# A change to a kernel

A Trainium2 kernel in raw Bass. Each change is traced through the code before it is run; then its result is given, and at the end why.

## The inputs

From the reference program:

~~~python
kernel_name = 'mk_perceiver_d1_seqx_r4_7b4057'
~~~

The reference program's inputs, by name, type and shape:

~~~text
x: float32 [32, 64, 512]
ctx_2048: float32 [32, 256, 512]
L0_xattn_wq: float32 [512, 512]
L0_xattn_bq: float32 [512]
L0_xattn_wkv: float32 [1024, 512]
L0_xattn_bkv: float32 [1024]
L0_xattn_wp: float32 [512, 512]
L0_xattn_bp: float32 [512]
L0_attn_norm_w: float32 [512]
L0_attn_in_proj_w: float32 [2048, 512]
L0_attn_conv_w: float32 [1024, 1, 4]
L0_attn_conv_b: float32 [1024]
L0_attn_x_proj_w: float32 [33, 1024]
L0_attn_dt_w: float32 [1024, 1]
L0_attn_dt_b: float32 [1024]
L0_attn_A_log: float32 [1024, 16]
L0_attn_D_param: float32 [1024]
L0_attn_out_proj_w: float32 [512, 1024]
L0_ffn_w1: float32 [2048, 512]
L0_ffn_g1: float32 [512]
L0_ffn_w2: float32 [2048, 512]
L0_ffn_g2: float32 [512]
L0_ffn_w3: float32 [512, 2048]
L0_ffn_g3: float32 [2048]
~~~

## The kernel

This version passes the check below. Parts that the changes do not touch are left out, as marked.

~~~python
from contextlib import ExitStack
import concourse.bass as bass
from concourse import mybir
F32 = mybir.dt.float32
BF16 = mybir.dt.bfloat16
F32R = mybir.dt.float32r
ALU = mybir.AluOpType
ACT = mybir.ActivationFunctionType
AX = mybir.AxisListType
P = 128
D = 512
B, L, LC = 32, 64, 256
NT = B * L
H, DH = 16, 32
DI = 1024
NS = 16
KC = 4
# ... lines 18 to 20 left out
BU = P // L
# ... lines 22 to 32 left out
        self.before, self.per = self.base + self.n, per
# ... lines 34 to 64 left out
def xattn(nc, io, c, xres, statsout, w):
    with ExitStack() as ctx:
        def sb(name, shape, dt=F32):
            return ctx.enter_context(nc.sbuf_tensor(name, shape, dt))
        def sem(name):
            return ctx.enter_context(nc.semaphore(name))
# ... lines 71 to 92 left out
        qblk = [sb(f"qblk{p}", [P, DC, BU, 4, L]) for p in range(2)]
        stats = sb("stats", [P, U, 6])
        mv = sb("mv", [P, U, 2])
# ... lines 96 to 115 left out
        psT = ctx.enter_context(nc.psum_tensor("psT", [P, 512], F32))
# ... lines 117 to 142 left out
        def _(sp):
            xs = io["x"].rearrange("(u p) d -> p u d", p=P)
            wkv = io["wkvT"].rearrange("(c p) k -> p c k", p=P)
            def load_first(p):
                sp.dma_start(ctx_raw[p], io["ctxT"][p]).then_inc(ctx_in[p], 16)
            load_first(0)
            sp.dma_start(wkv_raw[:, :, 0:D], wkv[:, :, 0:D]).then_inc(wk_in, 16)
            sp.dma_start(cols[:], io["qk_bias"]).then_inc(cols_in, 16)
            for n, name in enumerate(("wq", "wp")):
                sp.dma_start(wnat[n], io[name].rearrange("(c p) k -> p c k", p=P)).then_inc(wnat_in, 16)
            sp.dma_start(wkv_raw[:, :, D:2 * D], wkv[:, :, D:2 * D]).then_inc(wv_in, 16)
            for i in range(4):
                sp.dma_start(xres[:, 4 * i:4 * i + 4, :], xs[:, 4 * i:4 * i + 4, :]).then_inc(x_in[i], 16)
            sp.dma_start(bvB[:], io["bv"].partition_broadcast(P)).then_inc(vec_in, 16)
            sp.dma_start(bpB[:], io["bp"].partition_broadcast(P)).then_inc(vec_in, 16)
            load_first(1)
            sp.wait_ge(wint_made, 2)
            load_mamba(sp, io, w)
            def load(u, p):
                sp.wait_ge(kv_done, (u - 1) * BLK)
                sp.dma_start(ctx_raw[p], io["ctxT"][bass.ds(u, 1)].rearrange("a p c t -> (a p) c t")).then_inc(ctx_in[p], 16)
            with sp.Fori(1, U // 2) as i:
                for p in range(2):
                    load(2 * i + p, p)
            sp.wait_ge(kv_done, U * BLK)
            load_win(sp, io, w)
        @block.gpsimd
        def _(pool):
            def split_ctx(u, p):
                if not (type(u) is int and u < 2):
# ... lines 173 to 177 left out
                pool.tensor_tensor(ctx_lo[p].bitcast(F32R), ctx_raw[p], ctx_hi[p], ALU.subtract).then_inc(ctx_split, 1)
# ... lines 179 to 186 left out
            def spread_q(u, p, second):
                pool.wait_ge(ctx_split, min(u + 2, U) if type(u) is int else u + 2)
# ... lines 189 to 210 left out
        def _(dve):
# ... lines 212 to 214 left out
            def split_wkv(n):
                dve.wait_ge(wkv_hi_made, n + 1)
                part = slice(n * D, n * D + D)
                dve.tensor_tensor(wkv_lo[:, :, part].bitcast(F32R), wkv_raw[:, :, part], wkv_hi[:, :, part],
                                  ALU.subtract).then_inc(wkv_split, 1)
# ... lines 220 to 225 left out
            for n in range(2):
                for k in range(DC):
                    w = wnat[n][:, k, :]
                    link(dve.tensor_scalar(w, w, winv[:, n, k:k + 1], ROUND, ALU.mult, ALU.add))
                link(dve.tensor_scalar(wnat[n], wnat[n], ROUND + 127.0, ROUND - 127.0, ALU.min, ALU.max))
                dve.tensor_scalar(wint[n][:], wnat[n], ROUND, None, ALU.subtract).then_inc(wint_made, 1)
# ... lines 232 to 240 left out
            def statistics(units):
                for u in units:
                    if u % 4 == 0:
                        dve.wait_ge(x_in[u // 4], 16)
                    ins = dve.bn_stats(stats[:, u, :], xres[:, u, :])
                link(ins)
                for u in units:
                    ins = dve.bn_aggr(mv[:, u, :], stats[:, u, :])
                link(ins)
                v = slice(units.start, units.stop)
                dve.tensor_scalar(veps[:, v], mv[:, v, 1], 1e-5, None, ALU.add).then_inc(veps_made, 1)
# ... lines 252 to 254 left out
            def quantise(row, scratch_max, s, inv, out):
# ... lines 256 to 258 left out
                link(dve.tensor_scalar(row[:], row[:], inv[:, 0:1], ROUND, ALU.mult, ALU.add))
                link(dve.tensor_scalar(row[:], row[:], ROUND + 127.0, ROUND - 127.0, ALU.min, ALU.max))
                return dve.tensor_scalar(out[:], row[:], ROUND, None, ALU.subtract)
            def prepare(u, first=False):
                link(dve.tensor_scalar(xn[:], xres[:, bass.ds(u, 1), :].rearrange("p a d -> p (a d)"),
                                       mv[:, bass.ds(u, 1), 0], rstd[:, bass.ds(u, 1)], ALU.subtract, ALU.mult))
# ... lines 265 to 268 left out
            def queries(u, first=False):
# ... lines 270 to 277 left out
                dve.tensor_tensor(qT[:], qT[:], bqs[:].unsqueeze(2).to_broadcast([P, DC, P]), ALU.add).then_inc(qT_made, 1)
            def maxima(u, i):
                dve.wait_ge(s_done, u * BLK + i + 1)
                if not (type(u) is int and u * BLK + i < 2):
# ... lines 282 to 284 left out
            def evacuate(u, b):
                dve.wait_ge(o_done, u * BLK + (b + 1) * DC)
                for hp in range(2):
                    r, e = slice(L * hp, L * hp + L), hp * (DH + 1)
                    ins = dve.reciprocal(rden[r, b], o_pairs[r, :, :, e + DH])
                link(ins)
                on_v = on[b * L:(b + 1) * L, :].rearrange("t (k q g e) -> t k q g e", k=2, q=DC, g=2)
                for hp in range(2):
                    r, e = slice(L * hp, L * hp + L), hp * (DH + 1)
                    for k in range(2):
                        ins = dve.tensor_tensor(on_v[:, k, :, hp, :], o_pairs[r, k, :, e:e + DH],
                                                rden[r, b, k, :].unsqueeze(2).to_broadcast([L, DC, DH]), ALU.mult)
                ins.then_inc(on_made, 1)
            def normalise(u):
                dve.wait_ge(on_made, 2 * u + 2)
                link(dve.tensor_tensor(on[:], on[:], bvB[:], ALU.add))
                quantise(on, omax, so, iso, oint).then_inc(oint_made, 1)
            def residual(u):
# ... lines 303 to 305 left out
                link(dve.tensor_tensor(proj[:], proj[:], bpB[:], ALU.add))
                xu = xres[:, bass.ds(u, 1), :].rearrange("p a d -> p (a d)")
                link(dve.tensor_tensor(xu, xu, proj[:], ALU.add))
                dve.sem_inc(dve_turns, 1)
                dve.bn_stats(statsout[:, bass.ds(u, 1), :].rearrange("p a d -> p (a d)"), xu)
# ... lines 311 to 344 left out
        def _(act):
            def wkv_high(n):
                act.wait_ge((wk_in, wv_in)[n], 16)
                part = slice(n * D, n * D + D)
                act.copy(wkv_hi[:, :, part].bitcast(F32R), wkv_raw[:, :, part]).then_inc(wkv_hi_made, 1)
            def weights_out(n, k):
                act.wait_ge(w_turned, n * DC + k + 1)
                act.copy(wT[n][:, :, k * P:(k + 1) * P], psMb).then_inc(wT_made, 1)
            def kv_out(u, k, p, first=False):
# ... lines 354 to 358 left out
                else:
                    ins = act.copy(val[p][:, k - DC, :, 0:DH], psK[:, k % 2, :].rearrange("p (h e) -> p h e", e=DH))
                ins.then_inc(kv_made, 1)
            def xintT_out(u):
                act.wait_ge(xint_turned, u + 1)
                act.copy(xintT[:], psMb).then_inc(xintT_made, 1)
            def sx_out(u, first=False):
# ... lines 366 to 368 left out
                act.copy(sxB[:], psM[:, 0:P]).then_inc(sxB_made, 1)
            def ointT_out(u):
                act.wait_ge(oint_turned, u + 1)
                act.copy(ointT[:], psMb).then_inc(ointT_made, 1)
            def exps(u, i):
                n = u * BLK + i
                act.wait_ge(max_made, n + 1)
                if not (type(n) is int and n < 2):
                    act.wait_ge(p_turned, n - 1)
                for j in range(2):
                    ins = act.activation(prob[:, i % 2, j, :], psS[:, i % 2, j * LC:(j + 1) * LC], ACT.Exp,
                                         bias=nmax[:, i % 2, j:j + 1])
                ins.then_inc(exp_made, 1)
            def probT_out(u, i):
                n = u * BLK + i
                act.wait_ge(p_turned, n + 1)
                if not (type(n) is int and n < 2):
                    act.wait_ge(o_done, n - 1)
                act.copy(probT[:, i % 2].rearrange("p k t -> p (k t)"), psT[:]).then_inc(probT_made, 1)
            def unit(u, p, before=True, after=True):
                for i in range(BLK):
# ... lines 390 to 393 left out
                    if after:
                        kv_out(u + 1, i, 1 - p, first=type(u) is int and u == 0)
# ... lines 396 to 414 left out
            act.copy(swpB[:], psM[:]).then_inc(wT_made, 1)
# ... lines 416 to 425 left out
        def _(pe):
# ... lines 427 to 439 left out
            def turn_x(u, first=False):
                pe.wait_ge(xint_made, u + 1)
                if not first:
                    pe.wait_ge(qT_made, u)
                    if not (type(u) is int and u < 3):
# ... lines 445 to 478 left out
            def scores(u, i, p):
# ... lines 480 to 484 left out
                if not (type(n) is int and n < 2):
# ... lines 486 to 491 left out
            def turn_p(u, i):
                n = u * BLK + i
                pe.wait_ge(exp_made, n + 1)
                if not (type(n) is int and n < 1):
# ... lines 496 to 526 left out
            def unit(u, p, before=True, after=True):
                zero = type(u) is int and u == 0
# ... lines 529 to 560 left out
                    turn_weights(n // DC, n % DC)
                project_kv(0, DC + k, 0, True)
            spread_swp()
            turn_x(0, True)
            spread_sx(0, False)
            project_q(0)
            for k in range(AHEAD):
                project_kv(1, k, 1)
            scores(0, 0, 0)
            unit(0, 0, before=False)
            with pe.Fori(0, U // 2 - 1) as i:
                for p in range(2):
                    unit(2 * i + 1 + p, 1 - p)
            unit(U - 1, 1, after=False)
            values(U - 1, BLK - 1, 1)
            pe.wait_ge(out_read, U - 1 + 1)
            turn_o(U - 1)
            project_o(U - 1)
TG = 2 * P
BG = TG // L
NG = NT // TG
EC = DI // P
NQ = 4
SLOTS = EC * NS // NQ
XSLOT = [6, 10, 11, 12, 13, 14, 15, 16]
ZSLOT = [5, 17, 18, 19, 20, 24, 27, 30]
# ... lines 587 to 594 stand in the diff
EARLY = 2
DRIVES = [0, 4 * EARLY, 4 * EARLY + 8]
HALF = [slice(0, EARLY), slice(EARLY, EC)]
TILES = [t[1:] for t in sorted([(t, "x", k) for k, t in enumerate(XSLOT)] + [(t, "z", k) for k, t in enumerate(ZSLOT)])]
PLACE = {tile: n % 4 for n, tile in enumerate(TILES)}
BEFORE = {tile: (TILES[n - 4], n < 4) for n, tile in enumerate(TILES)}
def mamba_tensors(nc, ctx, win_at, win):
    def sb(name, shape, dt=F32):
        return ctx.enter_context(nc.sbuf_tensor(name, shape, dt))
    w = {
        "win_at": win_at, "win": win, "wout": sb("woutT", [P, EC, D]), "xproj": sb("xprojT", [P, EC, 2 * NS + 1]),
        "alog": sb("alog", [P, EC, NS]), "vec": sb("vec", [P, DC + EC * (KC + 4)]),
    }
    w["in"] = ctx.enter_context(nc.semaphore("mamba_weights_in"))
    return w
def load_win(sp, io, w):
    sp.dma_start(w["win"][:], io["win"].rearrange("(c p) k -> p c k", p=P)).then_inc(w["in"], 16)
def load_mamba(sp, io, w):
    for name in ("wout", "xproj"):
        sp.dma_start(w[name][:], io[name].rearrange("(c p) k -> p c k", p=P)).then_inc(w["in"], 16)
    sp.dma_start(w["alog"][:], io["alog"].rearrange("(c p) k -> p c k", p=P)).then_inc(w["in"], 16)
    sp.dma_start(w["vec"][:], io["vec"]).then_inc(w["in"], 16)
def mamba(nc, io, c, xres, statsin, statsout, w, w1_in):
    with ExitStack() as ctx:
        def sb(name, shape, dt=F32):
            return ctx.enter_context(nc.sbuf_tensor(name, shape, dt))
        def sem(name):
            return ctx.enter_context(nc.semaphore(name))
        vec = w["vec"]
        normw = vec[:, 0:DC]
        tap = vec[:, DC:DC + EC * KC].rearrange("p (c k) -> p c k", k=KC)
        conv_b, dt_w, dt_b, skip = (vec[:, DC + EC * (KC + n):DC + EC * (KC + n + 1)] for n in range(4))
        decay = sb("decay", [P, EC, NS])
        st = sb("ln_small", [P, 6, U])
        veps, rstd, rms, rr, gain, shift = (st[:, n, :] for n in range(6))
        mv = sb("mv_mamba", [P, U, 2])
        yr = sb("yr", [P, 2, D])
        xnT = sb("xnT", [P, DC, TG])
        xpad = sb("xpad", [P, 2, BG, L + KC - 1])
        cv = sb("cv", [P, 4, TG])
        thx, thz = sb("thx", [P, 2, TG]), sb("thz", [P, 2, TG])
# ... lines 636 to 645 stand in the diff
        psP = ctx.enter_context(nc.psum_tensor("psP", [P, 4, 512], F32))
        psT = ctx.enter_context(nc.psum_tensor("psT2", [P, 512], F32))
        psX = psT
        psO = ctx.enter_context(nc.psum_tensor("psO2", [P, 512], F32))
        dchain, achain, dve_turns = sem("dve_chain2"), sem("act_chain2"), sem("dve_turns2")
        sums_made, powers_made, zeros_made, aexp_made, ready = (sem(n) for n in (
            "sums_made", "powers_made", "zeros_made", "aexp_made", "ready"))
        yr_made, y_turned, xnT_made = sem("yr_made"), sem("y_turned"), sem("xnT_made")
        xt_done, zt_done, xp_done, ns_done, out_done = (sem(n) for n in (
            "xt_done", "zt_done", "xp_done", "ns_done", "out2_done"))
        xpad_made, xth_made, zth_made, xss_made, soft_made, dA_made = (sem(n) for n in (
            "xpad_made", "xth_made", "zth_made", "xss_made", "soft_made", "dA_made"))
        conv_made, u_made, zs_made, zraw_made, dt_made, scan_made, hc_made, gate_made, out_read = (sem(n) for n in (
            "conv_made", "u_made", "zs_made", "zraw_made", "dt_made", "scan_made", "hc_made", "gate_made", "out2_read"))
        du_made, dbu_made = sem("du_made"), sem("dbu_made")
        ssm_out, dtrow_in, turns = sem("ssm_out"), sem("dtrow_in"), sem("turns")
        bc_in = [sem(f"bc_in{q}") for q in range(4)]
        block = ctx.enter_context(nc.Block())
        @block.sync
        def _(sp):
            def wait(s, value):
                sp.wait_ge(s, value)
                sp.sem_inc(turns, 1)
            def rows(g, first=False):
                wait(xss_made, g + 1)
# ... lines 671 to 681 stand in the diff
                        wait(hc_made, last)
                        wait(dbu_made, last)
                    for n in range(2):
                        r = n * NS + q * NQ
                        sp.dma_start(bc[:, n, q * NQ:(q + 1) * NQ, :], ssm[r:r + NQ, :].partition_broadcast(P)).then_inc(bc_in[q], 16)
            rows(0, True)
            with sp.Fori(1, NG) as g:
                rows(g)
            sp.wait_ge(xt_done, EC * NG)
            sp.wait_ge(zt_done, EC * NG)
            sp.dma_start(w["win"][:], io["w1"].rearrange("(c p) k -> p c k", p=P)).then_inc(w1_in, 16)
        @block.gpsimd
        def _(pool):
            pool.memset(dA[:, :, :, :, 0:1], 0.0).then_inc(zeros_made, 1)
            pool.memset(xpad[:, :, :, 0:KC - 1], 0.0).then_inc(zeros_made, 1)
            pool.wait_ge(sums_made, 1)
            pool.tensor_tensor(rstd, veps, c["mhalf"][:, 0:U], ALU.pow).then_inc(powers_made, 1)
            pool.wait_ge(sums_made, 2)
            pool.tensor_tensor(rr, rms, c["mhalf"][:, 0:U], ALU.pow).then_inc(powers_made, 1)
            def drive(g, s, p):
                q = s % 4
                if s in DRIVES:
                    pool.wait_ge(du_made, len(DRIVES) * g + 1 + DRIVES.index(s))
                if s < 4:
                    pool.wait_ge(bc_in[q], 32 * g + 32)
                if not (type(g) is int and g == 0 and s < 4):
                    pool.wait_ge(ns_done, SLOTS * g + s - 3)
                pool.tensor_tensor(hs[:, s % 4], duT[:, s // 4, :].unsqueeze(1).to_broadcast([P, NQ, TG]),
                                   bc[:, 0, q * NQ:(q + 1) * NQ, :], ALU.mult).then_inc(dbu_made, 1)
            def inputs(g, part, p):
                r = slice(DRIVES[part] // 4, (DRIVES + [SLOTS])[part + 1] // 4)
                pool.wait_ge(dt_made, 2 * g + min(part, 1) + 1)
                pool.wait_ge(u_made, EC * (g + 1))
                pool.tensor_tensor(duT[:, r, :], dtT[:, r, :], uT[p][:, r, :], ALU.mult).then_inc(du_made, 1)
            def group(g, p, after=True):
                for s in range(SLOTS):
                    if s == 7:
                        inputs(g, 1, p)
                    if s == 12:
                        inputs(g, 2, p)
                    drive(g, s, p)
                if after:
                    inputs(g + 1, 0, 1 - p)
            inputs(0, 0, 0)
            group(0, 0)
            with pool.Fori(0, NG // 2 - 1) as i:
                for p in (1, 0):
                    group(2 * i + 2 - p, p)
            group(NG - 1, 1, after=False)
        @block.vector
        def _(dve):
            ch = Chain(dve, dchain)
            link = ch.link
            dve.wait_ge(w["in"], 80)
            for u in range(U):
                ins = dve.bn_aggr(mv[:, u, :], statsin[:, u, :])
            link(ins)
            link(dve.tensor_scalar(veps, mv[:, :, 1], 1e-5, None, ALU.add))
            dve.sem_inc(sums_made, 1)
            dve.tensor_scalar(vec[:, DC:DC + EC * (KC + 1)], vec[:, DC:DC + EC * (KC + 1)], 0.5, None, ALU.mult)
            dve.wait_ge(aexp_made, 1)
            dve.tensor_scalar(decay[:], decay[:], -1.0, None, ALU.mult).then_inc(ready, 1)
            dve.wait_ge(powers_made, 1)
            link(dve.tensor_tensor(rms, rstd, rstd, ALU.mult))
            link(dve.tensor_tensor(rms, rms, mv[:, :, 1], ALU.mult))
            link(dve.tensor_scalar(rms, rms, 1e-5, None, ALU.add))
            dve.sem_inc(sums_made, 1)
            link(dve.tensor_scalar(gain, rstd, 1.0, None, ALU.add))
            link(dve.tensor_tensor(shift, rstd, mv[:, :, 0], ALU.mult))
# ... lines 751 to 767 stand in the diff
                for t in range(KC - 1):
                    ins = dve.scalar_tensor_tensor(acc, xpad[:, k % 2, :, t:t + L], tap[:, k, t:t + 1], acc, ALU.mult, ALU.add)
                    if t < KC - 2:
                        link(ins)
                ins.then_inc(conv_made, 1)
            def finish_u(g, k, p, first=False):
                dve.wait_ge(xth_made, EC * g + k + 1)
                if k == 0 and not first:
                    dve.wait_ge(out_done, 2 * (g - 1))
                dve.scalar_tensor_tensor(uT[p][:, k, :], thx[:, k % 2, :], 1.0, cv[:, k % 4, :], ALU.add, ALU.mult).then_inc(u_made, 1)
            def finish_z(g, k):
                dve.wait_ge(zth_made, EC * g + k + 1)
                if not (type(g) is int and g == 0):
                    dve.wait_ge(gate_made, EC * (g - 1) + k + 1)
                dve.scalar_tensor_tensor(zs[:, k, :], thz[:, k % 2, :], 1.0, psP[:, PLACE["z", k], 0:TG], ALU.add, ALU.mult).then_inc(zs_made, 1)
# ... lines 783 to 789 stand in the diff
                dve.wait_ge(soft_made, 2 * g + half + 1)
                dve.scalar_tensor_tensor(dtT[:, r, :], dtT[:, r, :], 0.0, duT[:, r, :], ALU.max, ALU.add).then_inc(dt_made, 1)
            def scan(g, s):
                n = SLOTS * g + s + 1
# ... lines 794 to 800 stand in the diff
                dve.wait_ge(scan_made, SLOTS * g + s + 1)
                dve.tensor_tensor(hs[:, s % 4], hs[:, s % 4], bc[:, 1, q * NQ:(q + 1) * NQ, :], ALU.mult).then_inc(hc_made, 1)
            def gate(g, k, p):
                dve.wait_ge(ns_done, SLOTS * g + 4 * (k + 1))
                u = uT[p][:, k, :]
                link(dve.scalar_tensor_tensor(u, u, skip[:, k:k + 1], psY[:, k % 2, 0:TG], ALU.mult, ALU.add))
                dve.scalar_tensor_tensor(u, u, 0.5, zs[:, k, :], ALU.mult, ALU.mult).then_inc(gate_made, 1)
            def residual(g, a):
                dve.wait_ge(out_done, 2 * g + a + 1)
                v = bass.ds(2 * g + a, 1)
                x = xres[:, v, :].rearrange("p a d -> p (a d)")
                dve.tensor_tensor(x, x, psO[:], ALU.add).then_inc(out_read, 1)
                dve.wait_ge(out_read, 2 * g + a + 1)
                dve.sem_inc(dve_turns, 1)
# ... lines 815 to 824 stand in the diff
                    finish_u(g, XSLOT.index(s - LAG - 3), p, first)
                if s - LAG - 1 in ZSLOT:
                    finish_z(g, ZSLOT.index(s - LAG - 1))
                if s in (DSLOT, SLOTS):
                    dt_raw(g, s // SLOTS)
                if s in (DSLOT + 4, SLOTS + 4):
                    softplus(g, s // SLOTS)
            def group(g, p, before=True, after=True):
                for s in range(SLOTS):
                    if s < SLOTS - 1:
                        scan(g, s + 1)
                    elif after:
                        scan(g + 1, 0)
                    read_out(g, s)
                    if s == 1 and before:
                        gate(g - 1, EC - 1, 1 - p)
                    if s > 1 and s % 4 == 1:
                        gate(g, s // 4 - 1, p)
                    prepare(g, s + SLOTS, p)
                    if before and s in RSLOT:
                        residual(g - 1, RSLOT.index(s))
                    if after:
                        prepare(g + 1, s, 1 - p)
            prepare(0, 0, 0)
            for k in range(DC):
                ins = dve.tensor_scalar(w["win"][:, k, :], w["win"][:, k, :], normw[:, k:k + 1], None, ALU.mult)
            ins.then_inc(ready, 1)
            dve.wait_ge(ready, 2)
            for s in range(1, SLOTS):
                prepare(0, s, 0)
            scan(0, 0)
            group(0, 0, before=False)
            with dve.Fori(0, NG // 2 - 1) as i:
                ch.enter(i, 2 * 24)
                for p in (1, 0):
                    group(2 * i + 2 - p, p)
            ch.leave(NG // 2 - 1)
            group(NG - 1, 1, after=False)
            gate(NG - 1, EC - 1, 1)
            residual(NG - 1, 0)
            residual(NG - 1, 1)
        @block.scalar
        def _(act):
            ch = Chain(act, achain)
            act.wait_ge(w["in"], 80)
            act.activation(decay[:], w["alog"][:], ACT.Exp).then_inc(aexp_made, 1)
            act.wait_ge(zeros_made, 2)
            act.wait_ge(ready, 1)
# ... lines 873 to 885 stand in the diff
                if part == 0:
                    act.wait_ge(zraw_made, 2 * g + half + 1)
                    if not (type(g) is int and g == 0):
                        act.wait_ge(dbu_made, SLOTS * g - (1 - half) * 4 * (EC - EARLY))
                    ch.link(act.activation(duT[:, r, :], dtT[:, r, :], ACT.Abs))
                if part == 1:
                    ch.link(act.activation(duT[:, r, :], duT[:, r, :], ACT.Exp, scale=-1.0))
                if part == 2:
                    act.activation(duT[:, r, :], duT[:, r, :], ACT.Ln, bias=1.0).then_inc(soft_made, 1)
            def prepare(g, s, p):
                zero = type(g) is int and g == 0
                t = s - LAG
                if t in TSLOT:
                    a = TSLOT.index(t)
                    if a == 0 and not zero:
                        act.wait_ge(zt_done, EC * g)
                    act.wait_ge(y_turned, 2 * g + a + 1)
                    act.copy(xnT[:, :, a * P:(a + 1) * P], psT[:].rearrange("p (c t) -> p c t", c=DC)).then_inc(xnT_made, 1)
                if t in XSLOT:
                    k = XSLOT.index(t)
                    act.wait_ge(xt_done, EC * g + k + 1)
                    if k > 1 or not zero:
                        act.wait_ge(conv_made, EC * g + k - 1)
                    if k > 3 or not zero:
                        act.wait_ge(u_made, EC * g + k - 3)
                    src = psP[:, PLACE["x", k], 0:TG]
                    act.copy(xpad[:, k % 2, :, KC - 1:], src.rearrange("p (b t) -> p b t", b=BG))
                    act.activation(cv[:, k % 4, :], src, ACT.Identity, bias=conv_b[:, k:k + 1],
                                   scale=tap[:, k, KC - 1:KC]).then_inc(xpad_made, 1)
                if t - 2 in XSLOT:
                    k = XSLOT.index(t - 2)
                    act.wait_ge(conv_made, EC * g + k + 1)
                    if k > 1 or not zero:
                        act.wait_ge(u_made, EC * g + k - 1)
                    act.activation(thx[:, k % 2, :], cv[:, k % 4, :], ACT.Tanh).then_inc(xth_made, 1)
                if t in ZSLOT:
                    k = ZSLOT.index(t)
                    act.wait_ge(zt_done, EC * g + k + 1)
                    if k > 1 or not zero:
                        act.wait_ge(zs_made, EC * g + k - 1)
                    act.activation(thz[:, k % 2, :], psP[:, PLACE["z", k], 0:TG], ACT.Tanh, scale=0.5).then_inc(zth_made, 1)
                if t == SSLOT:
# ... lines 928 to 934 stand in the diff
            def group(g, p, after=True):
                for s in range(SLOTS):
                    if s < SLOTS - 1:
                        decays(g, s + 1, p)
                    elif after:
                        decays(g + 1, 0, 1 - p)
                    prepare(g, s + SLOTS, p)
                    if after:
                        prepare(g + 1, s, 1 - p)
            for s in range(SLOTS):
                prepare(0, s, 0)
            decays(0, 0, 0)
            group(0, 0)
            with act.Fori(0, NG // 2 - 1) as i:
                ch.enter(i, 2 * 4)
                for p in (1, 0):
                    group(2 * i + 2 - p, p)
            ch.leave(NG // 2 - 1)
            group(NG - 1, 1, after=False)
        @block.tensor
        def _(pe):
            def add_states(g, s):
                pe.wait_ge(hc_made, SLOTS * g + s + 1)
                k = s // 4
                if s % 4 == 0 and not (type(g) is int and g == 0 and k < 2):
                    pe.wait_ge(gate_made, EC * g + k - 1)
                for n in range(NQ):
                    ins = pe.matmul(psY[:, k % 2, 0:TG], c["ident"][:], hs[:, s % 4, n, :],
                                    start=(s % 4 == 0 and n == 0), stop=(s % 4 == 3 and n == NQ - 1))
                ins.then_inc(ns_done, 1)
            def project_out(g, a, part, p):
                if part == 0:
                    pe.wait_ge(gate_made, EC * (g + 1))
                    if not (type(g) is int and g == 0 and a == 0):
# ... lines 969 to 974 left out
            def prepare(g, s, p):
                zero = type(g) is int and g == 0
                if s in TSLOT:
                    a = TSLOT.index(s)
                    pe.wait_ge(yr_made, 2 * g + a + 1)
                    if a:
                        pe.wait_ge(xnT_made, 2 * g + a)
                    elif not zero:
                        pe.wait_ge(xss_made, g)
                    for m in range(DC):
                        ins = pe.transpose(psT[:, m * P:(m + 1) * P], yr[:, a, m * P:(m + 1) * P], c["ident"][:])
                    ins.then_inc(y_turned, 1)
                for kind, slots, done in (("x", XSLOT, xt_done), ("z", ZSLOT, zt_done)):
                    if s in slots:
                        k = slots.index(s)
# ... lines 990 to 994 left out
                        for m in range(DC):
                            r = (k if kind == "x" else EC + k) * P
                            ins = pe.matmul(psP[:, PLACE[kind, k], 0:TG], w["win"][:, m, r:r + P], xnT[:, m, :],
                                            start=(m == 0), stop=(m == DC - 1))
                        ins.then_inc(done, 1)
                if s == SSLOT:
                    pe.wait_ge(u_made, EC * (g + 1))
                    if not zero:
                        pe.wait_ge(xss_made, g)
                    for k in range(EC):
                        ins = pe.matmul(psX[0:2 * NS + 1, 0:TG], w["xproj"][:, k, :], uT[p][:, k, :],
                                        start=(k == 0), stop=(k == EC - 1))
                    ins.then_inc(xp_done, 1)
            def group(g, p, before=True, after=True):
                for s in range(SLOTS):
                    if before and s in OSLOT:
                        project_out(g - 1, OSLOT.index(s) // 3, OSLOT.index(s) % 3, 1 - p)
# ... lines 1012 to 1014 left out
            for s in range(SLOTS):
# ... lines 1016 to 1031 left out
def ffn_weights(nc, io, c, wb, coef, first, w1_in, statsin, mv, st, gains):
    with ExitStack() as ctx:
        def sb(name, shape, dt=F32):
            return ctx.enter_context(nc.sbuf_tensor(name, shape, dt))
        def sem(name):
            return ctx.enter_context(nc.semaphore(name))
# ... lines 1038 to 1046 left out
        veps, rstd, rms, rr = (st[:, n, :] for n in range(4))
# ... lines 1048 to 1051 left out
        with nc.Block() as block:
            @block.gpsimd
            def _(pool):
# ... lines 1055 to 1057 left out
                pool.tensor_tensor(rr, rms, c["mhalf"][:, 0:U], ALU.pow).then_inc(powers_made, 1)
            @block.sync
            def _(sp):
                for j, n in ((1, DC), (2, HK)):
                    sp.dma_start(raw[j].rearrange("p (c k) -> p c k", c=n),
                                 io[f"w{j + 1}"].rearrange("(c p) k -> p c k", p=P)).then_inc(w_in[j], 16)
                for t, name in ((gB[0], "g1"), (gB[1], "g2"), (g3B, "g3")):
                    sp.dma_start(t[:], io[name].partition_broadcast(P)).then_inc(g_in, 16)
            @block.vector
            def _(dve):
                link = Chain(dve, chain).link
                def integers(j, part):
                    dve.wait_ge(tanh_made, 2 * j + part + 1)
                    dve.tensor_scalar(flat[j][:, halves[part]], raw[j][:, halves[part]], ROUND, ROUND, ALU.add, ALU.subtract)
                for j in range(3):
                    dve.wait_ge(w_in[j], 16)
                    dve.tensor_reduce(sums[:, j:j + 1], raw[j][:, 0:VSHARE], AX.X, ALU.add, apply_absolute_value=True).then_inc(summed, 1)
# ... lines 1075 to 1077 left out
                    link(dve.tensor_scalar(inv[:, j:j + 1], mean[:, j:j + 1], EPS_W, None, ALU.add))
                    dve.reciprocal(inv[:, j:j + 1], inv[:, j:j + 1]).then_inc(mean_made, 1)
                    if j == 0:
                        for u in range(U):
                            ins = dve.bn_aggr(mv[:, u, :], statsin[:, u, :])
                        link(ins)
                        dve.tensor_scalar(veps, mv[:, :, 1], 1e-5, None, ALU.add).then_inc(sums_made, 1)
                        dve.wait_ge(powers_made, 1)
                        link(dve.tensor_tensor(rms, rstd, rstd, ALU.mult))
                        link(dve.tensor_tensor(rms, rms, mv[:, :, 1], ALU.mult))
                        dve.tensor_scalar(rms, rms, 1e-8, None, ALU.add).then_inc(sums_made, 1)
# ... lines 1089 to 1092 left out
                dve.tensor_tensor(rr, rr, rstd, ALU.mult)
# ... lines 1094 to 1096 left out
                link(dve.tensor_tensor(lns[:, 0, :], lns[:, 0, :], lns[:, 1, :], ALU.subtract))
# ... lines 1098 to 1111 left out
            def _(act):
                for j in range(3):
# ... lines 1114 to 1116 left out
                    for half in halves:
                        act.activation(raw[j][:, half], raw[j][:, half], ACT.Tanh, scale=inv[:, j:j + 1]).then_inc(tanh_made, 1)
                act.activation(lns[:, 0, :], mean[:], ACT.Ln, bias=1.0).then_inc(ln_made, 1)
                act.activation(lns[:, 1, :], mean[:], ACT.Ln, bias=1.0, scale=-1.0).then_inc(ln_made, 1)
def ffn(nc, io, c, xres, mv, st, wb, coef, gains):
    with ExitStack() as ctx:
        def sb(name, shape, dt=F32):
            return ctx.enter_context(nc.sbuf_tensor(name, shape, dt))
        def sem(name):
            return ctx.enter_context(nc.semaphore(name))
        rounder = c["rounder"]
        gB, g3B, g_in = gains
        rr = st[:, 3, :]
        yr = sb("yr3", [P, D])
# ... lines 1131 to 1142 left out
        psT = ctx.enter_context(nc.psum_tensor("psT3", [P, 3, 512], F32))
# ... lines 1144 to 1147 left out
        yr_made, ga1_made, ga2_made, isa_made, aint_made, aclip_made, a_turned, aT_made = (sem(n) for n in (
# ... lines 1149 to 1156 left out
        def _(sp):
            out = io["out"].rearrange("(u p) d -> u p d", p=P)
            with sp.Fori(0, U) as u:
                sp.wait_ge(row_made, u + 1)
                sp.dma_start(out[bass.ds(u, 1)].rearrange("a p d -> (a p) d"), row[:]).then_inc(stored, 16)
            sp.wait_ge(stored, 16 * U)
        @block.gpsimd
        def _(pool):
            pool.wait_ge(g_in, 48)
            def gained(u, first=False):
                pool.wait_ge(yr_made, u + 1)
                if not first:
                    pool.wait_ge(aint_made, 2 * u)
                pool.tensor_tensor(ga[:, 1, :], yr[:], gB[1][:], ALU.mult).then_inc(ga2_made, 1)
# ... lines 1171 to 1189 left out
        def _(dve):
# ... lines 1191 to 1193 left out
            def prepare(u, first=False):
                if not first:
                    dve.wait_ge(ga2_made, u)
                v = bass.ds(u, 1)
                dve.tensor_scalar(yr[:], xres[:, v, :].rearrange("p a d -> p (a d)"), mv[:, v, 0], rr[:, v],
                                  ALU.subtract, ALU.mult).then_inc(yr_made, 1)
                dve.wait_ge(yr_made, u + 1)
                if not first:
                    dve.wait_ge(aint_made, 2 * u - 1)
                link(dve.tensor_tensor(ga[:, 0, :], yr[:], gB[0][:], ALU.mult))
# ... lines 1204 to 1219 left out
            def hidden_slice(u, s, first=False):
# ... lines 1221 to 1226 left out
                link(dve.scalar_tensor_tensor(h, th[:, s % 2, :], 1.0, psG[:, s % 2, :], ALU.add, ALU.mult))
# ... lines 1228 to 1233 left out
            def mean_square(u):
                dve.wait_ge(sq_made, HC * (u + 1))
                link(dve.tensor_reduce(sq[:], ssq[:], AX.X, ALU.add))
                dve.tensor_scalar(sq[:], sq[:], 1.0 / F, 1e-8, ALU.mult, ALU.add).then_inc(sq_summed, 1)
# ... lines 1238 to 1248 left out
            def output_scale(u):
                if not (type(u) is int and u == 0):
                    dve.wait_ge(row_made, u)
                link(dve.tensor_scalar(k3[:, 0:1], sh[:], coef[:, 2:3], None, ALU.mult))
            def output(u, first=False):
# ... lines 1254 to 1256 left out
                dve.scalar_tensor_tensor(row[:], psD[:], k3[:, 0:1],
                                         xres[:, bass.ds(u, 1), :].rearrange("p a d -> p (a d)"),
                                         ALU.mult, ALU.add).then_inc(row_made, 1)
            def unit(u, n=2, ahead=True, after=True):
# ... lines 1261 to 1263 left out
                if n == 2:
                    output(u - 2, type(u) is int and u == 2)
# ... lines 1266 to 1305 left out
        def _(act):
            def inputs_out(u, first=False):
# ... lines 1308 to 1310 left out
                for j in range(2):
                    act.activation(qa[:, j, :], ga[:, j, :], ACT.Identity, bias=rounder[:, 0:1], scale=isa[:, j:j + 1]).then_inc(aint_made, 1)
# ... lines 1313 to 1316 left out
            def gates(u, s, first=False):
# ... lines 1318 to 1322 left out
                act.activation(th[:, s % 2, :], psG[:, s % 2, :], ACT.Tanh, scale=kk[:, 0:1]).then_inc(th_made, 1)
            def squares(u, s):
                act.wait_ge(h_made, HC * u + s + 1)
                if not (type(u) is int and u == 0 and s == 0):
                    act.wait_ge(sq_made, HC * u + s)
                if s == 0 and not (type(u) is int and u == 0):
                    act.wait_ge(sq_summed, u)
                act.activation(junk[:], hh[:, s % 2, :], ACT.Square, accum_out=ssq[:, s:s + 1]).then_inc(sq_made, 1)
            def hidden_out(u, first=False):
# ... lines 1332 to 1334 left out
                act.activation(qh[:], hg[:], ACT.Identity, bias=rounder[:, 0:1], scale=ish[:, 0:1]).then_inc(hint_made, 1)
            def hidden_turned(u, s):
                act.wait_ge(h_turned, HC * u + s + 1)
                if not (type(u) is int and u == 0):
# ... lines 1339 to 1341 left out
            def unit(u, before=True, after=True, first=False):
                gates(u, 1, first)
                if before:
                    hidden_out(u - 1, type(u) is int and u == 1)
# ... lines 1346 to 1376 left out
        def _(pe):
            def turn_inputs(u):
                for j in range(2):
                    pe.wait_ge(aclip_made, 2 * u + j + 1)
                    if type(u) is int and 0 < u < 3:
                        pe.wait_ge(aT_made, 2 * u - 1 + j)
                    elif not (type(u) is int and u == 0):
# ... lines 1384 to 1397 left out
            def turn_hidden(u, s):
                if s == 0:
                    pe.wait_ge(hclip_made, u + 1)
                if s == 0 and not (type(u) is int and u == 0):
# ... lines 1402 to 1404 left out
                elif s and type(u) is int and u >= U - 2:
# ... lines 1406 to 1411 left out
            def contract(u, s):
                pe.wait_ge(hT_made, HC * u + s + 1)
                if s == 0 and not (type(u) is int and u == 0):
# ... lines 1415 to 1449 left out
def program(nc, io, phases=3):
    with ExitStack() as ctx:
        xres = ctx.enter_context(nc.sbuf_tensor("xres", [P, U, D], F32))
# ... lines 1453 to 1458 left out
        with ExitStack() as mctx:
            w = mamba_tensors(nc, mctx, win_at, win)
            xattn(nc, io, c, xres, stats1, w)
            mamba(nc, io, c, xres, stats1, stats2, w, w1_in)
        wb = [ctx.enter_context(nc.sbuf_tensor(f"w{j}b", [P, n, F * DC // n], BF16)) for j, n in enumerate((DC, DC, HK))]
        coef = ctx.enter_context(nc.sbuf_tensor("coef", [P, 3], F32))
        mv = ctx.enter_context(nc.sbuf_tensor("mv_ffn", [P, U, 2], F32))
        st = ctx.enter_context(nc.sbuf_tensor("ln_small3", [P, 4, U], F32))
        gains = ([ctx.enter_context(nc.sbuf_tensor(f"g{n}B", [P, D], F32)) for n in (1, 2)],
                 ctx.enter_context(nc.sbuf_tensor("g3B", [P, F], F32)), ctx.enter_context(nc.semaphore("g_in")))
        ffn_weights(nc, io, c, wb, coef, win, w1_in, stats2, mv, st, gains)
        ffn(nc, io, c, xres, mv, st, wb, coef, gains)
def kernel(**inputs):
# ... lines 1472 to 1503 left out
    return r.results[0]["out_x"].reshape(B, L, D)
~~~

## The check

Each version is built for the chip and then run in the instruction-level simulator with its race detector on. The run must end, and the outputs must be finite and agree with the reference within bounds. A version can fail by a data race, a semaphore race, a deadlock, NaN or inf, wrong values, a read of memory that it has not written, or a refusal by the build. The simulator fills memory that was never written with NaN and refuses most reads of bytes that still belong to an earlier tile.

## Change 1, to the kernel above

~~~diff
--- before.py
+++ after.py
@@ -587,8 +587,6 @@
 TSLOT = [1, 2]
 SSLOT = 22
 DSLOT = 25
-NSLOT = [0, 1]
-ASLOT = [7, 10]
 OSLOT = [2, 3, 4, 7, 8, 9]
 RSLOT = [6, 11]
 LAG = 2
@@ -636,10 +634,10 @@
         uT = [sb(f"uT{p}", [P, EC, TG]) for p in range(2)]
         zs = sb("zs", [P, EC, TG])
         dtT, duT = sb("dtT", [P, EC, TG]), sb("duT", [P, EC, TG])
-        xss = sb("xss", [2 * NS + 1, TG])
-        dtrow = sb("dtrow", [P, TG])
+        xss = yr[0:2 * NS + 1, 0, 0:TG]
+        dtrow = yr[:, 1, 0:TG]
         bc = sb("bc", [P, 2, NS, TG])
-        dA = sb("dA", [P, 2, NQ, BG, L])
+        dA = sb("dA", [P, 4, NQ, BG, L])
         hs = sb("hs", [P, 4, NQ, TG])
         ssm = nc.dram_tensor("ssm_rows", (2 * NS + 1, TG), F32, kind="Internal").ap()
         psY = ctx.enter_context(nc.psum_tensor("psY", [P, 2, 512], F32))
@@ -671,11 +669,11 @@
                 if not first:
                     for q in range(4):
                         wait(bc_in[q], 32 * g)
-                sp.dma_start(ssm, xss[:]).then_inc(ssm_out, 16)
+                sp.dma_start(ssm, xss).then_inc(ssm_out, 16)
                 wait(ssm_out, 16 * g + 16)
                 if not first:
                     wait(zraw_made, 2 * g)
-                sp.dma_start(dtrow[:], ssm[2 * NS].partition_broadcast(P)).then_inc(dtrow_in, 16)
+                sp.dma_start(dtrow, ssm[2 * NS].partition_broadcast(P)).then_inc(dtrow_in, 16)
                 for q in range(4):
                     if not first:
                         last = SLOTS * g - 4 + q + 1
@@ -751,17 +749,15 @@
             dve.wait_ge(powers_made, 2)
             link(dve.tensor_tensor(rr, rr, rstd, ALU.mult))
             dve.wait_ge(zeros_made, 2)
-            def norm(g, a, first=False):
-                if a == 0 and not first:
+            def norm(g, first=False):
+                if not first:
                     dve.wait_ge(y_turned, 2 * g)
-                v = bass.ds(2 * g + a, 1)
-                dve.tensor_scalar(yr[:, a, :], xres[:, v, :].rearrange("p a d -> p (a d)"), mv[:, v, 0], rr[:, v],
-                                  ALU.subtract, ALU.mult).then_inc(yr_made, 1)
-            def add_norm(g, a):
-                dve.wait_ge(yr_made, 2 * g + a + 1)
-                v = bass.ds(2 * g + a, 1)
-                x = xres[:, v, :].rearrange("p a d -> p (a d)")
-                dve.tensor_scalar(x, x, gain[:, v], shift[:, v], ALU.mult, ALU.subtract)
+                    dve.wait_ge(zraw_made, 2 * g)
+                for a in range(2):
+                    x = xres[:, bass.ds(2 * g + a, 1), :].rearrange("p a d -> p (a d)")
+                    v = bass.ds(2 * g + a, 1)
+                    dve.tensor_scalar(yr[:, a, :], x, mv[:, v, 0], rr[:, v], ALU.subtract, ALU.mult).then_inc(yr_made, 1)
+                    dve.tensor_scalar(x, x, gain[:, v], shift[:, v], ALU.mult, ALU.subtract)
             def convolve(g, k):
                 dve.wait_ge(xpad_made, EC * g + k + 1)
                 acc = cv[:, k % 4, :].rearrange("p (b t) -> p b t", b=BG)
@@ -783,7 +779,7 @@
             def dt_raw(g, half):
                 dve.wait_ge(dtrow_in, 16 * g + 16)
                 for k in range(EC)[HALF[half]]:
-                    ins = dve.tensor_scalar(dtT[:, k, :], dtrow[:], dt_w[:, k:k + 1], dt_b[:, k:k + 1], ALU.mult, ALU.add)
+                    ins = dve.tensor_scalar(dtT[:, k, :], dtrow, dt_w[:, k:k + 1], dt_b[:, k:k + 1], ALU.mult, ALU.add)
                 ins.then_inc(zraw_made, 1)
             def softplus(g, half):
                 r = HALF[half]
@@ -794,7 +790,7 @@
                 dve.wait_ge(dA_made, n)
                 dve.wait_ge(dbu_made, n)
                 h = hs[:, s % 4].rearrange("p n t -> p (n t)")
-                dve.tensor_tensor_scan(h, dA[:, s % 2].rearrange("p n b t -> p (n b t)"), h, 0.0,
+                dve.tensor_tensor_scan(h, dA[:, s % 4].rearrange("p n b t -> p (n b t)"), h, 0.0,
                                        ALU.mult, ALU.add).then_inc(scan_made, 1)
             def read_out(g, s):
                 q = s % 4
@@ -815,10 +811,8 @@
                 dve.bn_stats(statsout[:, v, :].rearrange("p a d -> p (a d)"), x)
             def prepare(g, s, p):
                 first = type(g) is int and g < 2
-                if s in NSLOT:
-                    norm(g, NSLOT.index(s), type(g) is int and g == 0)
-                if s in ASLOT:
-                    add_norm(g, ASLOT.index(s))
+                if s == 0:
+                    norm(g, type(g) is int and g == 0)
                 if s - LAG - 1 in XSLOT:
                     convolve(g, XSLOT.index(s - LAG - 1))
                 if s - LAG - 3 in XSLOT:
@@ -873,13 +867,13 @@
             def decays(g, s, p):
                 if s in (0, 4 * EARLY):
                     act.wait_ge(dt_made, 2 * g + 1 + s // (4 * EARLY))
-                if not (type(g) is int and g == 0 and s < 2):
-                    act.wait_ge(scan_made, SLOTS * g + s - 1)
+                if not (type(g) is int and g == 0 and s < 4):
+                    act.wait_ge(scan_made, SLOTS * g + s - 3)
                 k = s // 4
                 d = dtT[:, k, :].rearrange("p (b t) -> p b t", b=BG)[:, :, 1:L]
                 for n in range(NQ):
                     m = s % 4 * NQ + n
-                    ins = act.activation(dA[:, s % 2, n, :, 1:L], d, ACT.Exp, scale=decay[:, k, m:m + 1])
+                    ins = act.activation(dA[:, s % 4, n, :, 1:L], d, ACT.Exp, scale=decay[:, k, m:m + 1])
                 ins.then_inc(dA_made, 1)
             def soften(g, half, part):
                 r = HALF[half]
@@ -928,7 +922,7 @@
                     act.wait_ge(xp_done, g + 1)
                     if not zero:
                         act.wait_ge(ssm_out, 16 * g)
-                    act.copy(xss[:], psX[0:2 * NS + 1, 0:TG]).then_inc(xss_made, 1)
+                    act.copy(xss, psX[0:2 * NS + 1, 0:TG]).then_inc(xss_made, 1)
                 for half, start in enumerate((DSLOT + 1, SLOTS + 1)):
                     if 0 <= s - start < 3:
                         soften(g, half, s - start)
~~~

### Trace

1. The diff, hunk by hunk.
 - `NSLOT` and `ASLOT` go.
 - `xss` and `dtrow` become views of `yr`: `yr[0:33, 0, 0:256]` and `yr[:, 1, 0:256]`. `dA` goes from 2 to 4 slots.
 - The two DMAs take the views without `[:]`.
 - `norm` does both halves and the in-place update of `xres`, adds a wait on `zraw_made`, and `add_norm` with its `yr_made` wait goes.
 - `dt_raw` and the `xss` copy take the views.
 - `scan` and `decays` index `s % 4`; the `decays` wait becomes `SLOTS * g + s - 3`.
 - `prepare` calls `norm` at s == 0 only.

2. Space, in bytes per partition. SLOTS = 8·16/4 = 32, TG = 256, BG = 4. xres 32768, win 32768, wout 16384, xproj 1056, alog 512, vec 272, decay 512, ln_small 384, mv 128, yr 4096, xnT 4096, xpad 2144, cv 4096, thx and thz 4096, uT 16384, zs 8192, dtT and duT 16384, bc 32768, dA 16384, hs 16384 sum to 209808. Two stats tensors add 768 (210576) and a float32 ident about 512 (211088). The usable figure on the SBUF page of the Trainium skill is about 208 KiB, or 212992. About 1900 bytes remain for the other constants, whose lines are left out. The printed part fits; the total cannot be completed.

3. The `dA` ring. Slot s%4 was last read by scan s−4, the (32g+s−3)th increment of `scan_made`. At g=0, s=4 the wait is 1, the scan of slot 0. At g=1, s=0 it is 29, scan 28 of group 0, which used slot 0. At g=7, s=31 it is 252, scan 27 of that group. `if not (type(g) is int and g == 0 and s < 4)` exempts only first uses. `pool.memset(dA[:, :, :, :, 0:1], 0.0)` covers all four slots, and ACT and DVE wait `zeros_made` 2. The ring is right.

4. Can deeper decays let `dt_raw` overwrite `dtT` under an ACT read? At s=25 of group g, `dt_raw(g+1, 0)` writes k 0 and 1. `scan(g, 26)` already waited for `dA_made` 32g+27, so decays for k < 2 are over. Half 1 comes at s=0 of the next group, after `scan(g+1, 1)`, whose wait covers all decays of group g. ACT's order of instructions is unchanged and its wait is looser, so no new cycle arises there.

5. `xss` over `yr[:, 0]`. ACT writes it at s=24, having waited `y_turned` 2g+1 and 2g+2 at s=3 and 4, so PE has finished reading both halves of `yr`. The DMA reads it after `xss_made` g+1. The next `norm(g+1)` writes the same bytes: DVE has waited `dtrow_in` 16g+16, and sync issued that DMA only after `wait(ssm_out, 16 * g + 16)`. The read of `xss` is over by then.

6. `dtrow` over `yr[:, 1]`. The DMA writes after `xss_made` g+1, which follows the `y_turned` waits, so the old `yr` half is free. Its readers are the two `dt_raw` calls on DVE. `norm(g+1)` comes after `dt_raw(g, 1)`, because `prepare(g, s + SLOTS, p)` precedes `prepare(g + 1, s, 1 - p)`. The added `dve.wait_ge(zraw_made, 2 * g)` waits for both halves of the preceding group. For g+1 = 1 it asks 2, which halves 0 and 1 of group 0 supply. The new alias is closed even against DVE's own reads.

7. Operands: fp32 SBUF views starting at partition 0, with whole free steps. ACT copies PSUM to 33 partitions, and the DMA broadcast writes 128 partitions of 256 elements. These are legal.

8. The removed block. `add_norm` held `dve.wait_ge(yr_made, 2 * g + a + 1)` before writing x in place. That wait ordered the write after the read of the same x by `norm`. In the new loop, `dve.tensor_scalar(yr[:, a, :], x, ...)` reads `xres[:, 2g+a, :]`, and the next Vector instruction, `dve.tensor_scalar(x, x, gain...)`, writes those 512 columns. The first increments `yr_made`, but nothing on DVE waits for it. Trip g=0, a=0: the pair is issued back to back, with no link or wait between them; a=1 is the same for unit 1.

9. Does the queue order suffice? The Vector page of the Trainium skill describes a drain between ops, but says it is a start-to-start gap and not a visibility fence, and that a next op which is not held starts earlier. Both ops read and write partitions from 0, so nothing there holds the second. The hazard the page measures is read-after-write; for write-after-read on one engine it gives no number. In-order streaming would probably keep the values right on silicon, but that is not an ordering by semaphore.

10. How does the kernel treat the same pattern elsewhere? `gate` reads `zs` on DVE and `finish_z` writes it on DVE after `dve.wait_ge(gate_made, EC * (g - 1) + k + 1)`, a wait for DVE's own increment. `output_scale` writes `k3` after `dve.wait_ge(row_made, u)`, again DVE's own read. The new `zraw_made` wait in step 6 is a third. So read-then-overwrite within DVE is ordered by a semaphore throughout, except at the new pair, where the old wait was dropped.

11. Other effects of moving the update of x to s=0: `residual(g, a)` is much later, behind `out_done`, and no other engine reads `xres` in this block. `gain` and `shift` are linked before. The half a=1 of `yr` is written one slot earlier, and `y_turned` 2g covers the old read of both halves.

12. Weighing. The buffer sharing and the ring close by their waits. The open place is the unwaited overwrite of `xres` in `norm`, met in the first call `prepare(0, 0, 0)`, on every schedule. Under a detector that asks for a semaphore between overlapping Vector instructions, it is a data race. The remaining chance is that the detector takes same-engine write-after-read as ordered, in which case the version should pass; the tight space is a lesser risk. The forecast is a data race on `xres`.

Verdict before the run: it fails with a data race (chance of passing: 30 in 100).

### Result

The version passed the check.

## Why change 1 passed

A near version deadlocked:

~~~text
DeadlockException: Deadlock detected!
simulate(): machine quiescent with 24 timeline(s) still parked — deadlock:
  core 0 I-2493: parked on SemWait { wait: SyncWait { sync_type: semaphore, id: 171, ant_name: Some("xss_made"), wait_mode: sem_ge_imm, wait_value: Some(1), wait_reg: None }, receive_overhead_ns: 0 }
  core 0 I-2581: parked on SemWait { wait: SyncWait { sync_type: semaphore, id: 178, ant_name: Some("dt_made"), wait_mode: sem_ge_imm, wait_value: Some(1), wait_reg: None }, receive_overhead_ns: 8 }
[cut]
~~~

From that version to this one (the hunks that bear on the fault; 7 others are left out):

~~~diff
--- before.py
+++ after.py
@@ -588,6 +588,4 @@
 SSLOT = 22
 DSLOT = 25
-NSLOT = [0, 0]
-ASLOT = [7, 10]
 OSLOT = [2, 3, 4, 7, 8, 9]
 RSLOT = [6, 11]
@@ -752,15 +750,13 @@
             link(dve.tensor_tensor(rr, rr, rstd, ALU.mult))
             dve.wait_ge(zeros_made, 2)
-            def norm(g, a, first=False):
-                if a == 0 and not first:
+            def norm(g, first=False):
+                if not first:
                     dve.wait_ge(y_turned, 2 * g)
-                v = bass.ds(2 * g + a, 1)
-                dve.tensor_scalar(yr[:, a, :], xres[:, v, :].rearrange("p a d -> p (a d)"), mv[:, v, 0], rr[:, v],
-                                  ALU.subtract, ALU.mult).then_inc(yr_made, 1)
-            def add_norm(g, a):
-                dve.wait_ge(yr_made, 2 * g + a + 1)
-                v = bass.ds(2 * g + a, 1)
-                x = xres[:, v, :].rearrange("p a d -> p (a d)")
-                dve.tensor_scalar(x, x, gain[:, v], shift[:, v], ALU.mult, ALU.subtract)
+                    dve.wait_ge(zraw_made, 2 * g)
+                for a in range(2):
+                    x = xres[:, bass.ds(2 * g + a, 1), :].rearrange("p a d -> p (a d)")
+                    v = bass.ds(2 * g + a, 1)
+                    dve.tensor_scalar(yr[:, a, :], x, mv[:, v, 0], rr[:, v], ALU.subtract, ALU.mult).then_inc(yr_made, 1)
+                    dve.tensor_scalar(x, x, gain[:, v], shift[:, v], ALU.mult, ALU.subtract)
             def convolve(g, k):
                 dve.wait_ge(xpad_made, EC * g + k + 1)
@@ -816,8 +812,6 @@
             def prepare(g, s, p):
                 first = type(g) is int and g < 2
-                if s in NSLOT:
-                    norm(g, NSLOT.index(s), type(g) is int and g == 0)
-                if s in ASLOT:
-                    add_norm(g, ASLOT.index(s))
+                if s == 0:
+                    norm(g, type(g) is int and g == 0)
                 if s - LAG - 1 in XSLOT:
                     convolve(g, XSLOT.index(s - LAG - 1))
~~~

The change fuses both halves of a group's normalisation into one call at `s == 0`. Each group must add two to `yr_made`, because PE waits `pe.wait_ge(yr_made, 2 * g + a + 1)`. The line that keeps this right is `for a in range(2):`, with `.then_inc(yr_made, 1)` inside.

The near version has `NSLOT = [0, 0]` and calls `norm(g, NSLOT.index(s), ...)`. `index(0)` always returns 0, so half 1 is never written. For group 0 `yr_made` stops at 1, and PE waits for 2. ACT then lacks `y_turned` 2, so no projection, `xss` or dt follows. The message fits: a wait on `xss_made` 1 (sync) and one on `dt_made` 1 (likely Pool, in `inputs(0, 0, 0)`).

The aliases hold through `y_turned` before the ACT copy, and through `dtrow_in` and `zraw_made` before the next `norm`. The `dA` ring holds through `SLOTS * g + s - 3`.

The unwaited read and overwrite of `x` are consecutive on one Vector queue. This run's pass shows that the detector does not report this pair. The Trainium skill calls that queue strict FIFO and measures stale reads only for read-after-write; the chip's behaviour for this pair is not run.

The trace in hindsight. Step 12 went wrong. Step 8 correctly found that nothing waits between `dve.tensor_scalar(yr[:, a, :], x, ...)` and `dve.tensor_scalar(x, x, gain[:, v], ...)`. Step 10 then gave three precedents ("ordered by a semaphore throughout"), and step 12 made the new pair a race. That the removed `yr_made` wait was needed was assumed.

The first instruction only reads `x`, the second reads it and overwrites it in place, on one engine with the same column pattern. Step 9 had noted that the measured hazard is read-after-write and that values would probably hold, yet the forecast rested on a detector rule that nothing printed states.

No step counted `yr_made` against PE's wait, the count on which the near version fails. The other numbers recount correctly: 209808 bytes, the waits 1, 29 and 252, and `zraw_made` 2.

To carry over. When a per-half call is fused or rescheduled, count its increments against the consumer's wait. When a same-engine wait on Vector is dropped, separate the read-after-write that the Trainium skill measures as stale from the write-after-read that it does not measure; the pass here speaks for this pair alone.
